# A change to a kernel

A Trainium2 kernel in raw Bass. Each change is traced through the code before it is run; then its result is given, and at the end why.

## The inputs

From the reference program:

~~~python
kernel_name = 'mk_flamingo_gated_d4_seqx_r8_c29ca9'
~~~

The reference program's inputs, by name, type and shape:

~~~text
x: float32 [16, 56, 256]
ctx_512: float32 [16, 1500, 64]
g_xattn: float32 [4]
g_ffn: float32 [4]
L0_xattn_Wq: float32 [256, 256]
L0_xattn_Wkv_expand: float32 [512, 64]
L0_xattn_Wout: float32 [256, 256]
L0_ffn_Wg: float32 [16, 256]
L0_ffn_W1: float32 [16, 176, 256]
L0_ffn_W2: float32 [16, 256, 176]
L0_ffn_W3: float32 [16, 176, 256]
L0_ffn_W1s: float32 [352, 256]
L0_ffn_W2s: float32 [256, 352]
L0_ffn_W3s: float32 [352, 256]
L1_xattn_Wq: float32 [2048, 256]
L1_xattn_w_kc_q: float32 [16, 128, 192]
L1_xattn_w_kc_kv: float32 [16, 128, 64]
L1_xattn_W_qr: float32 [16, 192, 64]
L1_xattn_W_kr: float32 [16, 64, 64]
L1_xattn_Wo: float32 [256, 2048]
L1_ffn_weight: float8_e4m3fn [256, 256]
L1_ffn_weight_scale: float32 []
L1_ffn_input_scale: bfloat16 []
L2_xattn_Wq: float32 [2048, 256]
L2_xattn_w_kc_q: float32 [16, 128, 192]
L2_xattn_w_kc_kv: float32 [16, 128, 64]
L2_xattn_W_qr: float32 [16, 192, 64]
L2_xattn_W_kr: float32 [16, 64, 64]
L2_xattn_Wo: float32 [256, 2048]
L2_ffn_router_w: float32 [256, 8]
L2_ffn_gate_w: float32 [8, 256, 512]
L2_ffn_up_w: float32 [8, 256, 512]
L2_ffn_down_w: float32 [8, 512, 256]
L3_xattn_Wq: float32 [2048, 256]
L3_xattn_w_kc_q: float32 [16, 128, 192]
L3_xattn_w_kc_kv: float32 [16, 128, 64]
L3_xattn_W_qr: float32 [16, 192, 64]
L3_xattn_W_kr: float32 [16, 64, 64]
L3_xattn_Wo: float32 [256, 2048]
L3_ffn_router_w: float32 [16, 256]
L3_ffn_expert_bias: float32 [16]
L3_ffn_gate_proj: float32 [16, 256, 224]
L3_ffn_up_proj: float32 [16, 256, 224]
L3_ffn_down_proj: float32 [16, 224, 256]
~~~

## The kernel

This version passes the check below. Parts that the changes do not touch are left out, as marked.

~~~python
from contextlib import ExitStack
import numpy as np
import concourse.bass as bass
from concourse import mybir
FP32 = mybir.dt.float32
F32R = mybir.dt.float32r
BF16 = mybir.dt.bfloat16
U8 = mybir.dt.uint8
I32 = mybir.dt.int32
ALU = mybir.AluOpType
ACT = mybir.ActivationFunctionType
AX = mybir.AxisListType
B, S, H, L, D = 16, 56, 256, 1500, 64
NH, K, CQ = 16, 128, 192
T = B * S
NT = T // 128
KC = H // 128
HALF = T // 2
NP = NH // 2
KP = 125
NC = L // KP
SB = 500
NS = L // SB
CG = NC // NS
CQH = CQ // 2
EPS = 1e-5
FP8_MAX = 448.0
HH = NH // 2
UNITS = NC
PAIRS = UNITS // 2
# ... lines 31 to 36 stand in the diff
    def mark(self, ins):
        self.n += 1
        ins.then_inc(self.sem, 1)
    def link(self, ins):
        self.mark(ins)
        self.eng.wait_ge(self.sem, self.n)
class Semaphores:
    EACH = 40
    def __init__(self, nc, stack):
        self.sets = [[stack.enter_context(nc.semaphore(f"set{i}_{n}")) for n in range(self.EACH)] for i in range(2)]
        self.used, self.turn = [0, 0], 0
    def start(self):
        self.turn = 1 - self.turn
        self.used[self.turn] = 0
    def take(self):
        n = self.used[self.turn]
        self.used[self.turn] = n + 1
        return self.sets[self.turn][n]
    def clear_earlier(self, sp):
        for sem in self.sets[1 - self.turn][:self.used[1 - self.turn]]:
            sp.sem_clear(sem)
class Stage:
# ... lines 59 to 66 left out
    def sb(self, name, shape, dt=FP32):
        return self.stack.enter_context(self.nc.sbuf_tensor(f"{self.name}_{name}", shape, dt))
    def sem(self, name):
        if not self.started:
            self.started = True
            self.semaphores.start()
        return self.semaphores.take()
# ... lines 74 to 77 left out
def load_inputs(nc, G):
    with Stage(nc, "load") as st:
        loaded, k0_done, tanh_done = st.sem("loaded"), st.sem("k0_done"), st.sem("tanh_done")
        k0 = st.sb("k0", [128, T])
        with nc.Block() as block:
            @block.sync
            def _(sp):
                Stage.semaphores.clear_earlier(sp)
                for dst, src in ((G["x"][:, :, :], G["x_in"]), (G["ident"][:, :], G["ident_in"]),
                                 (G["v0"][:, :, :], G["ctx0N"]), (k0[0:64, :], G["ctx0T"]), (k0[64:128, :], G["ctx0T"]),
                                 (G["gate"][:, 0:4], G["g_xattn"].broadcast_to([128, 4])),
                                 (G["gate"][:, 4:8], G["g_ffn"].broadcast_to([128, 4]))):
                    sp.dma_start(dst, src).then_inc(loaded, 16)
            @block.scalar
            def _(act):
                act.wait_ge(loaded, 112)
                act.activation(G["tanh"][:, :], G["gate"][:, :], ACT.Tanh).then_inc(tanh_done, 1)
            @block.vector
            def _(dve):
                dve.wait_ge(loaded, 112)
                dve.tensor_copy(G["k0"][:, 0, :], k0[:, :]).then_inc(k0_done, 1)
                dve.wait_ge(k0_done, 1)
                dve.tensor_tensor(G["k0"][:, 1, :], k0[:, :], G["k0"][:, 0, :].bitcast(FP32),
                                  ALU.subtract).then_inc(k0_done, 1)
class Rotation:
    def __init__(self, G, st):
        self.G = G
# ... lines 105 to 109 left out
        self.tables = st.sem("tables")
        self.in_n = [st.sem(f"in_n{u}") for u in range(2)]
        self.sin_n, self.cos_n, self.sum_n, self.turned, self.hi_t, self.lo_t = (
            st.sem(n) for n in ("sin_n", "cos_n", "sum_n", "turned", "hi_t", "lo_t"))
# ... lines 114 to 134 left out
    def sines(self, pool, i, m, u, first):
# ... lines 136 to 138 left out
        pool.tensor_tensor(self.cm[:], self.cn[:, u], self.sinN[:, :].unsqueeze(1).broadcast_to([KP, 2, NC * D]),
                           ALU.mult).then_inc(self.sin_n, 1)
    def cosines(self, dve, m, u):
        dve.wait_ge(self.sin_n, m + 1)
        dve.tensor_tensor(self.cn[:, u], self.cn[:, u], self.cosN[:, :].unsqueeze(1).broadcast_to([KP, 2, NC * D]),
                          ALU.mult).then_inc(self.cos_n, 1)
    def sums(self, dve, m, u, first):
# ... lines 146 to 151 left out
        for e in range(2):
            dve.tensor_tensor(cr[:, :, :, e], cn[:, :, :, e], cm[:, :, :, 1 - e], ALU.add).then_inc(self.sum_n, 1)
    def turn(self, pe, m, g, first):
        pe.wait_ge(self.sum_n, 2 * m + 2)
        if not first:
            pe.wait_ge(self.lo_t, 3 * m + g)
        for c in range(CG):
            last = pe.transpose(self.G["PS"][7][:, KP * c:KP * c + KP],
                                self.cr[:, CG * g + c].rearrange("p b d -> p (b d)"), self.G["ident"][0:KP, 0:KP])
        last.then_inc(self.turned, 1)
    def turned_highs(self, act, m, u, g):
# ... lines 163 to 165 left out
        act.activation(self.hi[:, u, SB * g:SB * g + SB], self.G["PS"][7][:, 0:SB], ACT.Copy).then_inc(self.hi_t, 1)
    def turned_lows(self, dve, m, u, g):
        dve.wait_ge(self.hi_t, 3 * m + g + 1)
        o = slice(SB * g, SB * g + SB)
        dve.tensor_tensor(self.lo[:, u, o], self.G["PS"][7][:, 0:SB], self.hi[:, u, o].bitcast(FP32),
                          ALU.subtract).then_inc(self.lo_t, 1)
# ... lines 172 to 188 left out
def normalise(nc, G, name, W=None):
    x, xT, PS, ident = G["x"], G["xT"], G["PS"], G["ident"]
    with Stage(nc, name) as st:
        stats, mv = st.sb("stats", [128, NT, 6]), st.sb("mv", [128, NT, 2])
        ve, sd, r, t = (st.sb(n, [128, NT]) for n in ("ve", "sd", "r", "t"))
        xn = st.sb("xn", [128, NT, H])
        chain, var_ready, sqrt_done, xn_ready, tr_done, copied = (
            st.sem(n) for n in ("chain", "var_ready", "sqrt_done", "xn_ready", "tr_done", "copied"))
        weights_in = st.sem("weights_in")
        with nc.Block() as block:
            @block.sync
            def _(sp):
                Stage.semaphores.clear_earlier(sp)
                if W:
                    W.load(sp, weights_in)
                    W.wait(sp, weights_in)
            @block.vector
            def _(dve):
                c = Count(dve, chain)
                for i in range(NT):
                    c.mark(dve.bn_stats(stats[:, i, :], x[:, i, :]))
                for i in range(NT):
                    dve.wait_ge(chain, i + 1)
                    c.mark(dve.bn_aggr(mv[:, i, :], stats[:, i, :]))
                dve.wait_ge(chain, c.n)
                dve.tensor_scalar(ve[:, :], mv[:, :, 1], EPS, None, ALU.add).then_inc(var_ready, 1)
                dve.wait_ge(sqrt_done, 1)
                c.link(dve.reciprocal(r[:, :], sd[:, :]))
                c.link(dve.tensor_tensor(t[:, :], r[:, :], r[:, :], ALU.mult))
                c.link(dve.tensor_tensor(t[:, :], t[:, :], ve[:, :], ALU.mult))
                c.link(dve.tensor_scalar(t[:, :], t[:, :], -0.5, 1.5, ALU.mult, ALU.add))
                c.link(dve.tensor_tensor(r[:, :], r[:, :], t[:, :], ALU.mult))
                for i in range(NT):
                    dve.tensor_scalar(xn[:, i, :], x[:, i, :], mv[:, i, 0:1], r[:, i:i + 1],
                                      ALU.subtract, ALU.mult).then_inc(xn_ready, 1)
            @block.scalar
            def _(act):
                act.wait_ge(var_ready, 1)
                act.activation(sd[:, :], ve[:, :], ACT.Sqrt).then_inc(sqrt_done, 1)
                for i in range(NT):
                    act.wait_ge(tr_done, i + 1)
                    act.activation(xT[:, :, 128 * i:128 * i + 128],
                                   PS[i][:, 0:256].rearrange("p (k n) -> p k n", k=KC), ACT.Copy).then_inc(copied, 1)
            @block.tensor
            def _(pe):
                for i in range(NT):
                    pe.wait_ge(xn_ready, i + 1)
                    for k in range(KC):
                        last = pe.transpose(PS[i][:, 128 * k:128 * k + 128], xn[:, i, 128 * k:128 * k + 128],
                                            ident[:, :])
                    last.then_inc(tr_done, 1)
def fold_small(nc, G, W, A, Bm):
    PS = G["PS"]
    wq, wk, wv, wo = (W[n] for n in ("wq", "wk", "wv", "wo"))
    with Stage(nc, "fold0") as st:
        a_ready, b_ready, a_done, b_done = (st.sem(n) for n in ("a_ready", "b_ready", "a_done", "b_done"))
        with nc.Block() as block:
            @block.sync
            def _(sp):
                Stage.semaphores.clear_earlier(sp)
            @block.tensor
            def _(pe):
                for g in range(4):
                    for h in range(4 * g, 4 * g + 4):
                        for k in range(KC):
                            o = (k * 4 + h % 4) * D
                            last = pe.matmul(PS[g][:, o:o + D], wq[:, h, 128 * k:128 * k + 128], wk[:, h, :],
                                             start=True, stop=True)
                    last.then_inc(a_ready, 1)
                for g in range(4):
                    for h in range(4 * g, 4 * g + 4):
                        o = h % 4 // 2 * H
                        last = pe.matmul(PS[4 + g][h % 2 * 64:h % 2 * 64 + 64, o:o + H], wv[:, h, :], wo[:, h, :],
                                         start=True, stop=True)
                    last.then_inc(b_ready, 1)
            @block.scalar
            def _(act):
                for g in range(4):
                    act.wait_ge(a_ready, g + 1)
                    act.activation(A[:, :, 4 * g:4 * g + 4, :],
                                   PS[g][:, :].rearrange("p (k h d) -> p k h d", k=KC, h=4),
                                   ACT.Copy).then_inc(a_done, 1)
            @block.vector
            def _(dve):
                for g in range(4):
                    dve.wait_ge(b_ready, g + 1)
                    dve.tensor_copy(Bm[:, 2 * g:2 * g + 2, :],
                                    PS[4 + g][:, :].rearrange("p (h n) -> p h n", h=2)).then_inc(b_done, 1)
def fold_latent(nc, G, l, W, A, Bm, Q=None, N=None):
    PS = G["PS"]
    rotated = Q is not None
    wq, wqr, wkr, wv, wo, wc = (W[n] for n in ("wq", "wqr", "wkr", "wv", "wo", "wc"))
    with Stage(nc, f"fold{l}") as st:
        M = None if rotated else st.sb("M", [K, NH, D])
        Nn = N if rotated else st.sb("N", [CQH, 2, NH, D])
        n_ready, b_ready, m_ready, a_ready = (st.sem(n) for n in ("n_ready", "b_ready", "m_ready", "a_ready"))
        n_done, b_done, m_done, a_high, a_done = (
            st.sem(n) for n in ("n_done", "b_done", "m_done", "a_high", "a_done"))
        with nc.Block() as block:
            @block.sync
            def _(sp):
                Stage.semaphores.clear_earlier(sp)
# ... lines 291 to 333 left out
            def _(act):
                for g in range(4):
                    act.wait_ge(n_ready, g + 1)
                    act.activation(Nn[:, :, 4 * g:4 * g + 4, :],
                                   PS[g][0:CQH, :].rearrange("p (c h d) -> p c h d", c=2, h=4),
                                   ACT.Copy).then_inc(n_done, 1)
                if rotated:
                    for h in range(NH):
                        act.wait_ge(a_ready, h + 1)
                        act.activation(Q[:, 0, h, :, :], PS[h % 4][:, 0:KC * CQ].rearrange("p (k q) -> p k q", k=KC),
                                       ACT.Copy).then_inc(a_high, 1)
                    return
                for g in range(2):
                    act.wait_ge(m_ready, g + 1)
                    act.activation(M[:, 8 * g:8 * g + 8, :], PS[g][:, :].rearrange("p (h d) -> p h d", h=8),
                                   ACT.Copy).then_inc(m_done, 1)
                for g in range(4):
                    act.wait_ge(a_ready, g + 1)
                    act.activation(A[:, :, 4 * g:4 * g + 4, :],
                                   PS[4 + g][:, :].rearrange("p (k h d) -> p k h d", k=KC, h=4),
                                   ACT.Copy).then_inc(a_done, 1)
            @block.vector
            def _(dve):
                for g in range(4):
                    dve.wait_ge(b_ready, g + 1)
                    dve.tensor_copy(Bm[:, 2 * g:2 * g + 2, :],
                                    PS[4 + g][:, :].rearrange("p (h n) -> p h n", h=2)).then_inc(b_done, 1)
                if rotated:
                    for h in range(NH):
                        dve.wait_ge(a_high, h + 1)
                        dve.tensor_tensor(Q[:, 1, h, :, :],
                                          PS[h % 4][:, 0:KC * CQ].rearrange("p (k q) -> p k q", k=KC),
                                          Q[:, 0, h, :, :].bitcast(FP32), ALU.subtract).then_inc(a_done, 1)
QUERY_GROUPS = [(2 * m + o, e) for e in range(2) for m in range(NP // 2) for o in range(2)]
HALF_STORES = NP // 2 * 16
def queries(nc, G, l, A, q_all):
    PS, xT = G["PS"], G["xT"]
    with Stage(nc, f"q{l}") as st:
        q_ready, hi_done, lo_done = (st.sem(n) for n in ("q_ready", "hi_done", "lo_done"))
# ... lines 373 to 375 left out
            def _(pe):
                for n, (p, e) in enumerate(groups):
                    if n >= 4:
                        pe.wait_ge(lo_done, 2 * (n - 3))
                    for k in range(KC):
                        last = pe.matmul(PS[n % 4][:, 0:HALF],
                                         A[:, k, 2 * p:2 * p + 2, :].rearrange("p h d -> p (h d)"),
                                         xT[:, k, HALF * e:HALF * e + HALF], start=k == 0, stop=k == KC - 1)
                    last.then_inc(q_ready, 1)
# ... lines 385 to 389 left out
                def _(sp):
                    Stage.semaphores.clear_earlier(sp)
def store_queries(block, G, l, q_all, groups, lo_done):
    @block.sync
    def _(sp):
        Stage.semaphores.clear_earlier(sp)
        store_groups(sp, G, l, q_all, groups, lo_done)
# ... lines 397 to 416 left out
def split_queries(block, PS, q_all, groups, q_ready, hi_done, lo_done):
# ... lines 418 to 422 left out
    def _(act):
        for n, (p, e) in enumerate(groups):
            act.wait_ge(q_ready, n + 1)
            for odd in range(2):
                src, hi, _ = places(n, p, e, odd)
                act.activation(hi, src, ACT.Copy).then_inc(hi_done, 1)
    @block.vector
    def _(dve):
        for n, (p, e) in enumerate(groups):
            dve.wait_ge(hi_done, 2 * n + 2)
            for odd in range(2):
                src, hi, lo = places(n, p, e, odd)
                dve.tensor_tensor(lo, src, hi.bitcast(FP32), ALU.subtract).then_inc(lo_done, 1)
def rotated_queries(nc, G, Q, N, q_all):
    PS, xT = G["PS"], G["xT"]
    with Stage(nc, "q2") as st:
# ... lines 439 to 441 left out
        x_high, x_split = st.sem("x_high"), st.sem("x_split")
        tables, big_ready, mul_done, rot_done, q_ready, hi_done, lo_done = (
            st.sem(n) for n in ("tables", "big_ready", "mul_done", "rot_done", "q_ready", "hi_done", "lo_done"))
        units = [(p, e, odd) for p, e in QUERY_GROUPS for odd in range(2)]
        with nc.Block() as block:
            @block.sync
            def _(sp):
                Stage.semaphores.clear_earlier(sp)
                sp.dma_start(cos[:, :, :], G["cosQ"]).then_inc(tables, 16)
                sp.dma_start(sin[:, :, :], G["sinQ"]).then_inc(tables, 16)
                store_groups(sp, G, 2, q_all, [(p, e) for p, e, odd in units if not odd], lo_done)
# ... lines 453 to 490 left out
            def _(act):
                act.activation(xh[:, :, :], xT[:, :, :], ACT.Copy).then_inc(x_high, 1)
                for g in range(len(units) // 2):
                    act.wait_ge(q_ready, 2 * g + 2)
                    for odd in range(2):
                        src, hi, _ = places(g, odd)
                        act.activation(hi, src, ACT.Copy).then_inc(hi_done, 1)
# ... lines 498 to 527 left out
            def _(pool):
                for u in range(len(units)):
                    pool.wait_ge(mul_done, 4 * u + 4)
                    pool.tensor_tensor(tc[:, u % 4], tc[:, u % 4], ts[:, u % 2], ALU.add).then_inc(rot_done, 1)
def attend_short(nc, G, q_all, ctxT):
    PS, ident, k0, v0 = G["PS"], G["ident"], G["k0"], G["v0"]
# ... lines 534 to 536 left out
    with Stage(nc, "att0") as st:
# ... lines 538 to 544 left out
        pad_done = st.sem("pad_done")
        mask_in, s_ready, masked, maxed, centred, exp_done, summed, inverted = (
            st.sem(n) for n in ("mask_in", "s_ready", "masked", "maxed", "centred", "exp_done", "summed", "inverted"))
        t_ready, t_copied, o_ready, o_scaled, c_ready, c_copied, placed = (
            st.sem(n) for n in ("t_ready", "t_copied", "o_ready", "o_scaled", "c_ready", "c_copied", "placed"))
# ... lines 550 to 558 left out
        with nc.Block() as block:
            @block.sync
            def _(sp):
                Stage.semaphores.clear_earlier(sp)
                sp.dma_start(mask[:, :, :], G["mask0"]).then_inc(mask_in, 16)
                rot.load_tables(sp)
                def step(i, m, u, first, fresh):
                    rot.load(sp, m, u, fresh)
                    if not first:
                        rot.store_values(sp, m - 1)
                    if not fresh:
                        rot.store_turned(sp, m - 2, u)
                pairs(sp, step)
                rot.store_values(sp, LAST)
                for u in range(2):
                    rot.store_turned(sp, LAST - 1 + u, u)
            @block.tensor
            def _(pe):
# ... lines 577 to 587 left out
                def step(m):
# ... lines 589 to 600 left out
                    for s in range(2):
# ... lines 602 to 608 left out
                        last.then_inc(o_ready, 1)
# ... lines 610 to 630 left out
            def _(dve):
                dve.wait_ge(mask_in, 16)
                dve.wait_ge(rot.tables, 64)
                def step(i, m, u, first, fresh):
                    for s in range(2):
                        n = 2 * m + s + 1
                        dve.wait_ge(s_ready, n)
                        dve.tensor_tensor(p[s], PS[s][:, 0:NT * S].rearrange("p (t k) -> p t k", t=NT),
                                          mask[:, :, :], ALU.add).then_inc(masked, 1)
# ... lines 640 to 642 left out
                        dve.tensor_tensor(p[s], p[s], mx[:, s, :].unsqueeze(2).broadcast_to([128, NT, S]),
                                          ALU.subtract).then_inc(centred, 1)
                    rot.cosines(dve, m, u)
                    for s in range(2):
                        n = 2 * m + s + 1
                        dve.wait_ge(exp_done, n)
                        dve.tensor_reduce(rs[:, s, :], p[s], AX.X, ALU.add).then_inc(summed, 1)
                        dve.wait_ge(summed, n)
                        dve.reciprocal(rs[:, s, :], rs[:, s, :]).then_inc(inverted, 1)
                    if not first:
                        rot.turned_lows(dve, m - 1, 1 - u, 0)
                    for s in range(2):
                        n = 2 * m + s + 1
                        dve.wait_ge(inverted, n)
                        dve.wait_ge(o_ready, n)
                        dve.tensor_tensor(oc[:, s, 0:NT, :], PS[4 + s][:, 0:NT * D].rearrange("p (t d) -> p t d", t=NT),
                                          rs[:, s, :].unsqueeze(2).broadcast_to([128, NT, D]),
                                          ALU.mult).then_inc(o_scaled, 1)
# ... lines 661 to 669 left out
            def _(act):
                def step(i, m, u, first, fresh):
# ... lines 672 to 674 left out
                    for s in range(2):
                        for g, (a, z) in enumerate(((0, W0), (W0, T))):
                            act.wait_ge(t_ready, 2 * (2 * m + s) + g + 1)
                            act.activation(pT[:, s, a:z], PS[2 + g][0:S, 0:z - a], ACT.Copy).then_inc(t_copied, 1)
# ... lines 679 to 691 left out
            def _(pool):
                pool.memset(oc[:, :, NT, :], 0.0).then_inc(pad_done, 1)
                pool.memset(pw[:, :, NT * S:], 0.0).then_inc(pad_done, 1)
                pool.wait_ge(rot.tables, 64)
                def place(m):
                    for s in range(2):
                        pool.wait_ge(c_copied, 2 * (2 * m + s) + 2)
                        for odd in range(2):
                            place_context(pool, ctxT, cT[:, s], (2 * m + s) * S, odd, placed)
                            pool.wait_ge(placed, 2 * (2 * m + s) + odd + 1)
                def step(i, m, u, first, fresh):
                    rot.sines(pool, i, m, u, first)
                    if not first:
                        pool.wait_ge(rot.sin_n, m + 1)
                        place(m - 1)
                pairs(pool, step)
                place(LAST)
def copy_context(act, bank, cT, odd, c_copied):
    n = (NT + 1 - odd) // 2
    tiles = cT.rearrange("p h s -> p (h s)").rearrange("p (t r) -> p t r", r=128)
    act.activation(tiles[:, odd:NT:2, :], bank[64 * odd:64 * odd + D, 0:128 * n].rearrange("p (t r) -> p t r", r=128),
                   ACT.Copy).then_inc(c_copied, 1)
# ... lines 714 to 716 left out
def attend_long(nc, G, l, ctxT):
    PS = G["PS"]
    with Stage(nc, f"att{l}") as st:
# ... lines 720 to 724 left out
        two, acc, one = st.sb("two", [KP, 3, 2, HALF]), st.sb("acc", [KP, 2, 2, HALF]), st.sb("one", [KP, 64])
# ... lines 726 to 728 left out
        kl_in, v_in, m_in, rs_in = ([st.sem(f"{n}{s}") for s in range(2)] for n in ("kl_in", "v_in", "m_in", "rs_in"))
        ones, st_ready, exp_done, pv_done, mx_ready, mx_done, paired, gathered = (
            st.sem(n) for n in ("ones", "st_ready", "exp_done", "pv_done", "mx_ready", "mx_done", "paired", "gathered"))
        nm_ready, nt_ready, high_done, cu_done, sums_ready, sm_done, sum_out, sum_in, inverted, rs_out, placed = (
            st.sem(n) for n in ("nm_ready", "nt_ready", "high_done", "cu_done", "sums_ready", "sm_done", "sum_out",
                                "sum_in", "inverted", "rs_out", "placed"))
        last_inverted, last_placed = st.sem("last_inverted"), st.sem("last_placed")
# ... lines 736 to 755 left out
        with nc.Block() as block:
# ... lines 757 to 813 left out
            def _(pe):
# ... lines 815 to 834 left out
                def turn(s, b):
                    pe.wait_ge(nm_ready, b + 1)
                    if not known(b, 2):
                        pe.wait_ge(sm_done, b - 1)
                    pe.matmul(PS[SUMMED][0:NT, 0:128], nm[:, s % 2, :], G["ident"][:, :],
                              start=True, stop=True).then_inc(nt_ready, 1)
# ... lines 841 to 883 left out
            def _(dve):
# ... lines 885 to 891 left out
                def pair(b, p):
# ... lines 893 to 898 left out
                    dve.tensor_tensor(two[:, p % 3], ex[:, a], ex[:, a + 1], ALU.add).then_inc(paired, 1)
                def invert(s, b):
# ... lines 901 to 903 left out
                    dve.reciprocal(rout[:, s % 2, :], rin[:, s % 2, :]).then_inc(inverted, 1)
# ... lines 905 to 923 left out
                dve.reciprocal(rsb[:, 1, :], PS[SUMMED][:, 0:HALF]).then_inc(last_inverted, 1)
                dve.wait_ge(last_inverted, 1)
                dve.wait_ge(pv_done, UNITS * B)
                dve.tensor_tensor(ctxT[:, :, (B - 1) * S:B * S], PS[WEIGHED][:, 0:HALF].rearrange("p (h s) -> p h s", s=S),
                                  rsb[:, 1, :].rearrange("p (h s) -> p h s", s=S), ALU.mult).then_inc(last_placed, 1)
            @block.scalar
            def _(act):
# ... lines 931 to 938 left out
                def numerators(s, b):
# ... lines 940 to 942 left out
                    act.activation(cu[:, s % 2, :], PS[WEIGHED][:, 0:HALF], ACT.Copy).then_inc(cu_done, 1)
                def row_sums(b):
# ... lines 945 to 947 left out
                    act.activation(sm[:, :], PS[SUMMED][:, 0:HALF], ACT.Copy).then_inc(sm_done, 1)
                def high(s, b):
# ... lines 950 to 952 left out
                    act.activation(nmh[:, s % 2, :], PS[SUMMED][0:NT, 0:128],
                                   ACT.Copy).then_inc(high_done, 1)
# ... lines 955 to 967 left out
            def _(pool):
# ... lines 969 to 971 left out
                pool.memset(one[:, :], 1.0).then_inc(ones, 1)
                def gather(b, n):
                    a = acc[:, b % 2]
                    pool.wait_ge(paired, PAIRS * b + n // 2 * 2 + 2)
                    if n == 1 and b >= 2:
                        pool.wait_ge(sums_ready, b - 1)
                    if n > 1:
                        pool.wait_ge(gathered, GATHERS * b + n - 1)
                    pool.tensor_tensor(a, two[:, 0] if n == 1 else a, two[:, n % 3], ALU.add).then_inc(gathered, 1)
                def place(b):
                    s = b % 2
                    pool.wait_ge(rs_in[s], b // 2 * 32 + 32)
                    pool.wait_ge(cu_done, b + 1)
                    c, r = (m[:, s, :].rearrange("p (h s) -> p h s", s=S) for m in (cu, rsb))
                    pool.tensor_tensor(ctxT[:, :, b * S:b * S + S], c, r, ALU.mult).then_inc(placed, 1)
                pool.wait_ge(ones, 2)
                for b in range(B):
                    for n in range(1, PAIRS if b < B - 1 else PAIRS - 2):
                        gather(b, n)
# ... lines 991 to 999 stand in the diff
                Stage.semaphores.clear_earlier(sp)
                if l == 0:
                    sp.wait_ge(G["kvn_out"], B // 2 * 32)
                    for u in range(2):
# ... lines 1004 to 1020 stand in the diff
        wr, tie = st.sb("wr", [128, KC, E]), st.sb("tie", [128, E * E])
        bias = st.sb("bias", [128, E])
        lg, e, key = st.sb("lg", [128, NT, E]), st.sb("e", [128, NT, E]), st.sb("key", [128, NT, E])
        gt, eq = st.sb("gt", [128, NT, E * E]), st.sb("eq", [128, NT, E * E])
        rank, z = st.sb("rank", [128, NT, E]), st.sb("z", [128, NT])
        comb, combT = st.sb("comb", [128, NT, rows]), st.sb("combT", [rows, T])
        in_w, lg_ready, to_exp, exp_done, chain, comb_ready, tr_ready, tr_copied, stored = (
            st.sem(n) for n in ("in_w", "lg_ready", "to_exp", "exp_done", "chain", "comb_ready", "tr_ready",
                                "tr_copied", "stored"))
        loads = [(wr[:, :, :], G[f"L{l}_router"]), (tie[:, :], G[f"tie{E}"])]
        if kind == "renormalised":
            loads.append((bias[:, :], G["L3_bias"].broadcast_to([128, E])))
        with nc.Block() as block:
            @block.sync
            def _(sp):
                Stage.semaphores.clear_earlier(sp)
                for dst, src in loads:
                    sp.dma_start(dst, src).then_inc(in_w, 16)
                sp.wait_ge(tr_copied, 2)
                halves = ((0, E), (E, rows)) if rows > E else ((0, E // 2), (E // 2, E))
                for a, z in halves:
                    sp.dma_start(G["comb"][a:z, :], combT[a:z, :]).then_inc(stored, 16)
                sp.wait_ge(stored, 32)
            @block.tensor
            def _(pe):
                pe.wait_ge(in_w, 16 * len(loads))
                for t in range(NT):
                    for k in range(KC):
                        last = pe.matmul(PS[0][:, t * E:t * E + E], xT[:, k, 128 * t:128 * t + 128], wr[:, k, :],
                                         start=k == 0, stop=k == KC - 1)
                last.then_inc(lg_ready, 1)
                pe.wait_ge(comb_ready, 1)
                for t in range(NT):
                    last = pe.transpose(PS[1 + t // 4][0:rows, t % 4 * 128:t % 4 * 128 + 128], comb[:, t, :],
                                        ident[:, :])
                    if t in (3, NT - 1):
                        last.then_inc(tr_ready, 1)
            @block.scalar
            def _(act):
                act.wait_ge(to_exp, 1)
                act.activation(e[:, :, :], (lg if kind == "sigmoid" else e)[:, :, :], ACT.Exp,
                               scale=-1.0 if kind == "sigmoid" else 1.0).then_inc(exp_done, 1)
                for g, (a, b) in enumerate(((0, 512), (512, T))):
                    act.wait_ge(tr_ready, g + 1)
                    act.activation(combT[:, a:b], PS[1 + g][0:rows, 0:b - a], ACT.Copy).then_inc(tr_copied, 1)
            @block.vector
            def _(dve):
                c = Count(dve, chain)
# ... lines 1069 to 1072 left out
                if kind == "renormalised":
                    c.link(dve.tensor_tensor(lg[:, :, :], logits, bias[:, :].unsqueeze(1).broadcast_to(wide), ALU.add))
                else:
                    c.link(dve.tensor_copy(lg[:, :, :], logits))
                if kind == "sigmoid":
                    dve.engine_nop().then_inc(to_exp, 1)
                    dve.wait_ge(exp_done, 1)
                    c.link(dve.tensor_scalar(e[:, :, :], e[:, :, :], 1.0, None, ALU.add))
                    c.link(dve.reciprocal(e[:, :, :], e[:, :, :]))
                    values = e
                else:
                    c.link(dve.tensor_reduce(z[:, :], lg[:, :, :], AX.X, ALU.max))
                    dve.tensor_tensor(e[:, :, :], lg[:, :, :], z[:, :].unsqueeze(2).broadcast_to(wide),
                                      ALU.subtract).then_inc(to_exp, 1)
# ... lines 1087 to 1092 left out
                dve.wait_ge(chain, c.n)
                c.link(dve.tensor_tensor(eq[:, :, :], eq[:, :, :], tie[:, :].unsqueeze(1).broadcast_to([128, NT, E * E]),
                                         ALU.mult))
                c.link(dve.tensor_tensor(gt[:, :, :], gt[:, :, :], eq[:, :, :], ALU.add))
# ... lines 1097 to 1104 left out
                if kind == "sigmoid":
                    dve.tensor_tensor(comb[:, :, 0:E], e[:, :, :], rank[:, :, :], ALU.mult).then_inc(comb_ready, 1)
# ... lines 1107 to 1111 left out
                dve.tensor_tensor(comb[:, :, 0:E], key[:, :, :], z[:, :].unsqueeze(2).broadcast_to(wide),
                                  ALU.mult).then_inc(comb_ready, 1)
def experts(nc, G, l, chunks, group_rows, groups_per_expert, W):
    PS, xT, x, ident = G["PS"], G["xT"], G["x"], G["ident"]
    GU = 2 * KC * 128
    groups = 128 // group_rows
    with Stage(nc, f"moe{l}") as st:
# ... lines 1119 to 1125 left out
        w_in = [st.sem(f"w_in{s}") for s in range(2)]
        cb_in = [st.sem(f"cb_in{s}") for s in range(2)]
        x_high, x_split, gu_high, gu_split, d_high, d_split = (
            st.sem(n) for n in ("x_high", "x_split", "gu_high", "gu_split", "d_high", "d_split"))
        gu_ready, silu_done, comb_done, h_made, h_high, h_split, d_done = (
            st.sem(n) for n in ("gu_ready", "silu_done", "comb_done", "h_made", "h_high", "h_split", "d_done"))
        o_copied, tr_ready, x_done = (st.sem(n) for n in ("o_copied", "tr_ready", "x_done"))
        weights_in = st.sem("weights_in")
# ... lines 1134 to 1145 left out
        with nc.Block() as block:
# ... lines 1147 to 1167 left out
            def _(pe):
# ... lines 1169 to 1203 left out
                for t in range(NT):
                    if t == 0:
                        pe.wait_ge(o_copied, 2 * KC)
                    if t >= 4:
                        pe.wait_ge(x_done, t - 3)
# ... lines 1209 to 1213 left out
            def _(act):
                def gu_part(i, s):
                    act.wait_ge(w_in[s], i * 16 + 16)
                    act.activation(w[:, s, 0, 0:GU], raw[:, s, 0:GU], ACT.Copy).then_inc(gu_high, 1)
                def d_part(i, s):
                    act.activation(w[:, s, 0, GU:], raw[:, s, GU:], ACT.Copy).then_inc(d_high, 1)
                def chunk(i, s, first, more):
                    c = 2 * i + s
                    for e in range(2):
# ... lines 1223 to 1232 left out
                        act.activation(h[:, s, 0, e, :], hf[:, e, :], ACT.Copy).then_inc(h_high, 1)
                gu_part(0, 0)
                act.activation(xs[:, 0], xT[:, :, :], ACT.Copy).then_inc(x_high, 1)
# ... lines 1236 to 1238 left out
                for e in range(2):
                    act.activation(oT[:, 0, HALF * e:HALF * e + HALF], PS[4 + e][:, 0:HALF],
                                   ACT.Copy).then_inc(o_copied, 1)
            @block.gpsimd
            def _(pool):
                def chunk(i, s, first, more):
                    pool.wait_ge(cb_in[s], i * 32 + 32)
                    for e in range(2):
                        n = 2 * (2 * i + s) + e
                        pool.wait_ge(silu_done, n + 1)
                        pool.tensor_tensor(sc[:, e, :], sg[:, e, :], cb[:, s, HALF * e:HALF * e + HALF],
                                           ALU.mult).then_inc(comb_done, 1)
                emit(pool, chunk)
            @block.vector
            def _(dve):
                def gu_part(c, s):
                    dve.wait_ge(gu_high, c + 1)
                    dve.tensor_tensor(w[:, s, 1, 0:GU], raw[:, s, 0:GU], w[:, s, 0, 0:GU].bitcast(FP32),
                                      ALU.subtract).then_inc(gu_split, 1)
                def d_part(c, s):
                    dve.wait_ge(d_high, c + 1)
                    dve.tensor_tensor(w[:, s, 1, GU:], raw[:, s, GU:], w[:, s, 0, GU:].bitcast(FP32),
                                      ALU.subtract).then_inc(d_split, 1)
                def chunk(i, s, first, more):
                    c = 2 * i + s
                    for e in range(2):
                        n = 2 * c + e
                        dve.wait_ge(comb_done, n + 1)
                        dve.tensor_tensor(hf[:, e, :], PS[2 * e + 1][:, 0:HALF], sc[:, e, :],
                                          ALU.mult).then_inc(h_made, 1)
# ... lines 1269 to 1271 left out
                        dve.tensor_tensor(h[:, s, 1, e, :], hf[:, e, :], h[:, s, 0, e, :].bitcast(FP32),
                                          ALU.subtract).then_inc(h_split, 1)
                gu_part(0, 0)
                dve.wait_ge(x_high, 1)
                dve.tensor_tensor(xs[:, 1], xT[:, :, :], xs[:, 0].bitcast(FP32), ALU.subtract).then_inc(x_split, 1)
# ... lines 1277 to 1281 left out
                for t in range(NT):
                    dve.wait_ge(tr_ready, t + 1)
                    dve.scalar_tensor_tensor(x[:, t, :], PS[t % 4][:, 0:H], G["tanh"][:, 4 + l:5 + l], x[:, t, :],
                                             ALU.mult, ALU.add).then_inc(x_done, 1)
def quantised_linear(nc, G, W):
    PS, xT, x = G["PS"], G["xT"], G["x"]
    with Stage(nc, "fp8") as st:
# ... lines 1289 to 1294 left out
        weights_in, in_w, chain, w_ready, q_ready, o_ready, x_done = (
            st.sem(n) for n in ("weights_in", "in_w", "chain", "w_ready", "q_ready", "o_ready", "x_done"))
        with nc.Block() as block:
            @block.sync
            def _(sp):
                Stage.semaphores.clear_earlier(sp)
                sp.dma_start(w8[:, :, :], G["L1_w8"]).then_inc(in_w, 16)
                sp.dma_start(s16[:, :], G["L1_in_scale"].broadcast_to([128, 1])).then_inc(in_w, 16)
                sp.dma_start(ws[:, :], G["L1_w_scale"].broadcast_to([128, 1])).then_inc(in_w, 16)
                W.load(sp, weights_in)
                W.wait(sp, weights_in)
            @block.vector
            def _(dve):
                c = Count(dve, chain)
                dve.wait_ge(in_w, 48)
                c.link(dve.tensor_copy(sf[:, :], s16[:, :]))
                c.link(dve.reciprocal(rs[:, :], sf[:, :]))
                c.link(dve.tensor_tensor(sw[:, :], sf[:, :], ws[:, :], ALU.mult))
                c.link(dve.tensor_tensor(sw[:, :], sw[:, :], G["tanh"][:, 5:6], ALU.mult))
                c.link(dve.tensor_scalar(y[:, :, :], xT[:, :, :], rs[:, :], FP8_MAX, ALU.mult, ALU.min))
                c.link(dve.tensor_scalar(y[:, :, :], y[:, :, :], -FP8_MAX, None, ALU.max))
                c.link(dve.tensor_scalar(step[:, :, :].bitcast(I32), y[:, :, :].bitcast(I32), 0x7F800000, None,
                                         ALU.bitwise_and))
                c.link(dve.tensor_scalar(step[:, :, :], step[:, :, :], 2.0 ** -6, 1.5 * 2.0 ** 20, ALU.max, ALU.mult))
                c.link(dve.tensor_tensor(y[:, :, :], y[:, :, :], step[:, :, :], ALU.add))
                dve.tensor_tensor(q[:, :, :], y[:, :, :], step[:, :, :], ALU.subtract).then_inc(q_ready, 1)
                c.link(dve.tensor_copy(wi[:, :, :], w8[:, :, :]))
                c.link(dve.tensor_scalar(wm[:, :, :], wi[:, :, :], 0x7F, 20, ALU.bitwise_and, ALU.logical_shift_left))
                c.link(dve.tensor_scalar(wm[:, :, :], wm[:, :, :], 0x40000000, None, ALU.bitwise_or))
                c.link(dve.tensor_scalar(wv[:, :, :], wm[:, :, :].bitcast(FP32), 2.0 ** -8, None, ALU.mult))
                c.link(dve.tensor_scalar(w2[:, :, :], wv[:, :, :], 2.0, -2.0 ** -6, ALU.mult, ALU.add))
                c.link(dve.tensor_tensor(wv[:, :, :], wv[:, :, :], w2[:, :, :], ALU.min))
                c.link(dve.tensor_scalar(wi[:, :, :], wi[:, :, :], 0x80, None, ALU.bitwise_and))
                c.link(dve.tensor_scalar(w2[:, :, :], wi[:, :, :], -1.0 / 64, 1.0, ALU.mult, ALU.add))
                dve.tensor_tensor(wb[:, :, :], wv[:, :, :], w2[:, :, :], ALU.mult).then_inc(w_ready, 1)
                for t in range(NT):
                    dve.wait_ge(o_ready, t + 1)
                    dve.scalar_tensor_tensor(x[:, t, :], PS[t][:, 0:H], sw[:, :], x[:, t, :],
                                             ALU.mult, ALU.add).then_inc(x_done, 1)
            @block.tensor
            def _(pe):
                pe.wait_ge(q_ready, 1)
                pe.wait_ge(w_ready, 1)
                for t in range(NT):
                    for k in range(KC):
                        last = pe.matmul(PS[t][:, 0:H], q[:, k, 128 * t:128 * t + 128], wb[:, k, :],
                                         start=k == 0, stop=k == KC - 1)
                    last.then_inc(o_ready, 1)
# ... lines 1343 to 1353 left out
def program(nc, G, out):
    with ExitStack() as stack:
        def sb(name, shape, dt=FP32):
            return stack.enter_context(nc.sbuf_tensor(name, shape, dt))
# ... lines 1358 to 1363 left out
        G["x"], G["xT"] = sb("x", [128, NT, H]), sb("xT", [128, KC, T])
        G["ident"], G["gate"], G["tanh"] = sb("ident", [128, 128]), sb("gate", [128, 8]), sb("tanh", [128, 8])
        G["PS"] = Banks(stack.enter_context(nc.psum_tensor("banks", [128, 8 * 512], FP32)))
        Stage.semaphores = Semaphores(nc, stack)
        G["qk_in"] = [stack.enter_context(nc.semaphore(f"qk_in{s}")) for s in range(4)]
        G["q_out"] = [stack.enter_context(nc.semaphore(f"q_out{e}")) for e in range(2)]
        G["kvn_out"] = stack.enter_context(nc.semaphore("kvn_out"))
        G["kvt_out"] = [stack.enter_context(nc.semaphore(f"kvt_out{u}")) for u in range(2)]
        for l in range(4):
            attention(nc, G, l)
        feed_forward(nc, G, 3, None)
        with Stage(nc, "store") as st:
            stored = st.sem("stored")
            with nc.Block() as block:
                @block.sync
                def _(sp):
                    Stage.semaphores.clear_earlier(sp)
# ... lines 1381 to 1387 stand in the diff
        E, top, kind, rows, width = MOE[l]
        group_rows = np.gcd(width, 128).item()
        route(nc, G, l, E, top, kind, rows)
        experts(nc, G, l, CHUNKS[l], group_rows, width // group_rows, W)
def attention(nc, G, l):
    with Stage(nc, f"keep{l}") as keep:
        Bm = keep.sb("B", [128, NP, H])
        if l == 0:
            G["k0"], G["v0"] = keep.sb("k0", [128, 2, T], F32R), keep.sb("v0", [S, B, D])
            load_inputs(nc, G)
        else:
            G["kh"], G["qt"] = keep.sb("kh", [128, 4, L], F32R), keep.sb("qt", [128, 4, NH * S], F32R)
            G["top"], G["nm"] = keep.sb("top", [128, 2, NT, NS]), keep.sb("nm", [128, 2, NT])
            G["nmh"] = keep.sb("nmh", [NT, 2, 128], F32R)
        with Stage(nc, f"mats{l}") as st:
            if l == 2:
                Q, N = st.sb("Q", [128, 2, NH, KC, CQ], F32R), st.sb("N", [CQH, 2, NH, D])
            else:
                A = st.sb("A", [128, KC, NH, D])
            with Stage(nc, f"weights{l}") as weights:
                W = FoldWeights(G, weights, l)
                if l:
                    feed_forward(nc, G, l - 1, W)
                normalise(nc, G, f"norma{l}", None if l else W)
# ... lines 1412 to 1438 left out
def laid_out(i):
# ... lines 1440 to 1445 left out
    a = {
        "x_in": c(i["x"].reshape(NT, 128, H).transpose(1, 0, 2)),
# ... lines 1448 to 1459 left out
    HD = H // NH
    wkv = i["L0_xattn_Wkv_expand"]
    a["L0_wq"] = c(i["L0_xattn_Wq"].reshape(NH, HD, H).transpose(1, 0, 2))
# ... lines 1463 to 1502 left out
    arrays, G = {}, {}
    for name, a in laid_out({k: np.asarray(v) for k, v in inputs.items()}).items():
        arrays[f"{name}_dram"] = a
        G[name] = nc.dram_tensor(f"{name}_dram", a.shape, mybir.dt.from_np(a.dtype), kind="ExternalInput").ap()
# ... lines 1507 to 1510 left out
~~~

## The check

Each version is built for the chip and then run in the instruction-level simulator with its race detector on. The run must end, and the outputs must be finite and agree with the reference within bounds. A version can fail by a data race, a semaphore race, a deadlock, NaN or inf, wrong values, a read of memory that it has not written, or a refusal by the build. The simulator fills memory that was never written with NaN and refuses most reads of bytes that still belong to an earlier tile.

## Change 1, to the kernel above

~~~diff
--- before.py
+++ after.py
@@ -31,6 +31,7 @@
 RING = 4
 PIECES = NS * NT
 PARTS = ((0, 0), (0, 1), (1, 0))
+NORMALISED = (0, 1, 3)
 class Count:
     def __init__(self, eng, sem):
         self.eng, self.sem, self.n = eng, sem, 0
@@ -991,9 +992,14 @@
                         if n == 3 and b:
                             place(b - 1)
 def project_out(nc, G, l, Bm, ctxT):
-    PS, x = G["PS"], G["x"]
+    PS, x, xT, ident = G["PS"], G["x"], G["xT"], G["ident"]
+    follows = l in NORMALISED
     with Stage(nc, f"out{l}") as st:
-        o_ready, x_done = st.sem("o_ready"), st.sem("x_done")
+        stats, mv = st.sb("stats", [128, NT, 6]), st.sb("mv", [128, NT, 2])
+        ve, sd, r, t2 = (st.sb(n, [128, NT]) for n in ("ve", "sd", "r", "t"))
+        xn = st.sb("xn", [128, NT, H])
+        o_ready, x_done, chain, var_ready, sqrt_done, xn_ready, tr_done, copied = (
+            st.sem(n) for n in ("o_ready", "x_done", "chain", "var_ready", "sqrt_done", "xn_ready", "tr_done", "copied"))
         with nc.Block() as block:
             @block.sync
             def _(sp):
@@ -1004,17 +1010,58 @@
                         sp.wait_ge(G["kvt_out"][u], B // 4 * 32)
             @block.tensor
             def _(pe):
+                def turn(t):
+                    pe.wait_ge(xn_ready, t + 1)
+                    for k in range(KC):
+                        last = pe.transpose(PS[t][:, 128 * k:128 * k + 128], xn[:, t, 128 * k:128 * k + 128], ident[:, :])
+                    last.then_inc(tr_done, 1)
                 for t in range(NT):
                     for h in range(NP):
                         last = pe.matmul(PS[t][:, 0:H], ctxT[:, h, 128 * t:128 * t + 128], Bm[:, h, :],
                                          start=h == 0, stop=h == NP - 1)
                     last.then_inc(o_ready, 1)
+                    if follows and t >= 2:
+                        turn(t - 2)
+                if follows:
+                    turn(NT - 2)
+                    turn(NT - 1)
             @block.vector
             def _(dve):
+                c = Count(dve, chain)
                 for t in range(NT):
+                    one = slice(t, t + 1)
                     dve.wait_ge(o_ready, t + 1)
                     dve.scalar_tensor_tensor(x[:, t, :], PS[t][:, 0:H], G["tanh"][:, l:l + 1], x[:, t, :],
                                              ALU.mult, ALU.add).then_inc(x_done, 1)
+                    if not follows:
+                        continue
+                    dve.wait_ge(x_done, t + 1)
+                    c.link(dve.bn_stats(stats[:, t, :], x[:, t, :]))
+                    c.link(dve.bn_aggr(mv[:, t, :], stats[:, t, :]))
+                    dve.tensor_scalar(ve[:, one], mv[:, t, 1:2], EPS, None, ALU.add).then_inc(var_ready, 1)
+                    dve.wait_ge(sqrt_done, t + 1)
+                    c.link(dve.reciprocal(r[:, one], sd[:, one]))
+                    c.link(dve.tensor_tensor(t2[:, one], r[:, one], r[:, one], ALU.mult))
+                    c.link(dve.tensor_tensor(t2[:, one], t2[:, one], ve[:, one], ALU.mult))
+                    c.link(dve.tensor_scalar(t2[:, one], t2[:, one], -0.5, 1.5, ALU.mult, ALU.add))
+                    c.link(dve.tensor_tensor(r[:, one], r[:, one], t2[:, one], ALU.mult))
+                    dve.tensor_scalar(xn[:, t, :], x[:, t, :], mv[:, t, 0:1], r[:, one],
+                                      ALU.subtract, ALU.mult).then_inc(xn_ready, 1)
+            @block.scalar
+            def _(act):
+                if not follows:
+                    return
+                def copy(t):
+                    act.wait_ge(tr_done, t + 1)
+                    act.activation(xT[:, :, 128 * t:128 * t + 128],
+                                   PS[t][:, 0:KC * 128].rearrange("p (k n) -> p k n", k=KC), ACT.Copy).then_inc(copied, 1)
+                for t in range(NT):
+                    act.wait_ge(var_ready, t + 1)
+                    act.activation(sd[:, t:t + 1], ve[:, t:t + 1], ACT.Sqrt).then_inc(sqrt_done, 1)
+                    if t >= 3:
+                        copy(t - 3)
+                for t in range(NT - 3, NT):
+                    copy(t)
 def route(nc, G, l, E, top, kind, rows):
     PS, xT, ident = G["PS"], G["xT"], G["ident"]
     with Stage(nc, f"route{l}") as st:
@@ -1381,7 +1428,8 @@
                     sp.dma_start(out, G["x"][:, :, :]).then_inc(stored, 16)
                     sp.wait_ge(stored, 16)
 def feed_forward(nc, G, l, W):
-    normalise(nc, G, f"normf{l}")
+    if l not in NORMALISED:
+        normalise(nc, G, f"normf{l}")
     if l == 1:
         quantised_linear(nc, G, W)
     else:
~~~

### Trace

1. The diff, hunk by hunk.
- Hunk 1: adds `NORMALISED = (0, 1, 3)`.
- Hunk 2: `project_out` binds `xT`, `ident`, `follows`; allocates `stats` [128,7,6], `mv` [128,7,2], `ve`, `sd`, `r`, `t2` [128,7], `xn` [128,7,256]; takes six more semaphores.
- Hunk 3, PE: `turn(t)` transposes `xn[:, t]` into `PS[t][:, 0:256]`, incrementing `tr_done`.
- Hunk 3, DVE: a per-tile layer norm after each `x` update, using `chain`, `var_ready`, `sqrt_done`, `xn_ready`.
- Hunk 3, ACT: a new block with Sqrt per tile and `copy(t)` from `PS[t]` to `xT`.
- Hunk 4: `feed_forward` skips `normalise` for l = 0, 1, 3.

Constants: T = 896, NT = 7, KC = 2, NP = 8.

2. Hunks 1 and 4: does every feed-forward still get its normalised `xT`? `attention(l)` calls `feed_forward(nc, G, l - 1, W)` for l = 1..3, and `program` calls `feed_forward(nc, G, 3, None)`. `project_out(l)` updates `x` with `G["tanh"][:, l:l + 1]`, the attention gate, so it precedes feed-forward l. For l = 0, 1, 3 the new code writes all seven 128-column slices of `xT`. For l = 2 `follows` is false and `normf2` still runs. The call of `project_out` is in lines 1412 to 1438, left out. In the printed lines between it and `feed_forward`, the `keep` and `mats` stages only allocate, and `FoldWeights(G, weights, l)` is not printed. `x` and `xT` belong to `program` and outlive the stage. The removed call had `W=None`, so no weight load goes with it, and all its waits were on its own stage's semaphores.

3. Semaphore sets. Eight are taken, against `EACH = 40`. `start()` flips `turn` at each stage's first `sem`, and `clear_earlier` clears the other set. With `normf{l}` gone, the next stage is `fp8` or `route{l}`; each opens with `Stage.semaphores.clear_earlier(sp)`, which clears the eight of `out{l}`. `out{l}` itself takes the set that the attention stage cleared at its start. Alternation holds whatever the number of stages. For l = 2, six semaphores are taken, never incremented, and cleared at zero.

4. Space. New bytes per partition: 168 + 56 + 4 × 28 + 7168 = 7504, allocated for l = 2 as well. The attention stage's own buffers are released by then; the sizes still live are in left-out lines, so no total can be formed.

5. DVE same-engine dependencies, tile t.
- `bn_stats` reads `x[:, t, :]`, just written: `dve.wait_ge(x_done, t + 1)` stands between them.
- `bn_aggr` reads `stats` after a `c.link`; the `ve` instruction reads `mv` after a `c.link`.
- `ve[:, one]` carries only `var_ready`, yet `t2 * ve` reads it on DVE. Is it ordered? ACT waits `var_ready >= t + 1`, its Sqrt increments `sqrt_done`, and DVE waits `sqrt_done >= t + 1` before `reciprocal`. The chain through ACT covers it.
- `r` and `t2` pass through five links. The last link precedes the `xn` instruction, whose pointer scalars `mv[:, t, 0:1]` and `r[:, one]` are both fp32.

`chain` counts 7 per tile: 7 after t = 0, 28 after t = 3, 49 after t = 6. One engine increments it and waits after each increment. Each tile touches only its own column, so no buffer is reused across tiles.

6. PSUM bank t, three users in turn. The projection writes `PS[t][:, 0:256]`, DVE reads it after `o_ready >= t + 1`, and `turn(t)` overwrites the same columns. Can the transpose meet DVE's read? `pe.wait_ge(xn_ready, t + 1)` follows the `xn` instruction, which DVE issues only after `x_done >= t + 1`, the completion of that read. ACT's `copy(t)` waits `tr_done >= t + 1`, attached to the second transpose. The Trainium skill, "TensorE: Matmul & The Clock Gate", states that matmuls start and end in program order and that a transpose is a matmul, so the first is complete too. Nothing writes bank t after that in this stage. Concurrent work lies in other banks: while ACT copies bank 0 at its trip t = 3, DVE is at bank 3 or 4. Each accumulation group of eight matmuls closes before a `turn` is issued, and in another bank, so the written-bits are undisturbed.

7. Is there a wait cycle? PE order: mm0, mm1, mm2, turn0, mm3, turn1, mm4, turn2, mm5, turn3, mm6, turn4, turn5, turn6. ACT order: s0, s1, s2, s3, copy0, s4, copy1, s5, copy2, s6, copy3, copy4, copy5, copy6.
- First trips: mm0 to mm2 have no waits. DVE tile 0 needs `o_ready` 1 and s0, which needs `var_ready` 1; `xn_ready` becomes 1 and turn0 runs.
- Middle: DVE tile 4 needs mm4, behind turn1 (`xn_ready` 2, met after tile 1). It needs s4, behind copy0 (`tr_done` 1, met by turn0).
- Last: tile 6 needs mm6, behind turn3 (`xn_ready` 4), and s6, behind copy2 (`tr_done` 3, turn2, which needs `xn_ready` 3). turn5 and turn6 need 6 and 7, and copy6 needs `tr_done` 7.

Every wait points to an earlier tile, or to an earlier step of the same tile. The turns run in order 0..6, so `tr_done` = t + 1 identifies tile t, and all counts end at 7 from a single engine each.

8. Other accesses to `xT` and `xn`. `xn[:, t]` is written before `xn_ready` and read after. The matmuls read `ctxT` and `Bm`, not `xT`, and the SP block only clears semaphores and waits. Earlier readers of `xT` are in the query stages; the next are in `route` or `fp8`, in later blocks. `copied` is not awaited, so the order to the next reader rests on the block end; the Stage exit is in left-out lines 59 to 66, and the removed `normalise` used that boundary for the same write.

9. Operand legality. Transposes are fp32 [128,128] from SBUF into PSUM, 256 columns within a 512-column bank. ACT reads PSUM and writes SBUF, [128,2,128] on both sides. The small DVE operands are [128,1] fp32 from partition 0, so two SBUF inputs share a quadrant. For l = 2 the scalar body returns with no instruction; how the builder treats an empty body, the Trainium skill does not say, and the printed lines show no check against it.

10. Values. Per column: `ve` = variance + EPS, `r` = 1/sqrt, refined by r × (1.5 − 0.5 × r² × ve), then (x − mean) × r. `mv[:, t, 1:2]` is the element that `mv[:, :, 1]` gave for tile t. The input is the updated `x`, as `normf` read it, so the arithmetic is the same element for element.

11. Forecast. No fault follows from the printed lines: semaphores are single-sourced, waits are acyclic, and values are unchanged. The riskiest new access is the transpose over `PS[t]` after DVE's read, closed by `pe.wait_ge(xn_ready, t + 1)` behind `dve.wait_ge(x_done, t + 1)`. The residual risk lies in left-out lines: the SBUF total with 7504 more bytes, then the empty scalar body for l = 2. The version is expected to pass.

Verdict before the run: it passes the check (chance of passing: 88 in 100).

### Result

The version passed the check. It also gave the right result on a Trainium2 chip.

## Why change 1 passed

A near version failed with a data race:

~~~text
PsumBankConflict: PSUM bank conflict (core 0): Activation READ(banks) and the earlier PE WRITE(banks) both use PSUM bank 7, partitions 0-31, and nothing orders them: the earlier instruction is PE instruction #738 and engine Activation is only synchronized with PE instructions through #736.
Prior Instruction I-2158 :  PE Matmult out=[dt.float32@banks_set+3968:[[4096, 128], [1, 128]]] in=[dt.float32@ident_set:[[128, 128], [1, 128]], dt.float32@out0_xn_set+384:[[1792, 128], [1, 128]]] start_tensor_calc=True stop_tensor_calc=True is_transpose=True tile_size=(128, 128) tile_position=(0, 0)  update:S[set0_6]++1
[cut]
~~~

From that version to this one:

~~~diff
--- before.py
+++ after.py
@@ -1013,9 +1013,6 @@
                 def turn(t):
                     pe.wait_ge(xn_ready, t + 1)
-                    if t >= 2:
-                        pe.wait_ge(copied, t - 1)
                     for k in range(KC):
-                        o = (t % 2 * KC + k) * 128
-                        last = pe.transpose(PS[7][:, o:o + 128], xn[:, t, 128 * k:128 * k + 128], ident[:, :])
+                        last = pe.transpose(PS[t][:, 128 * k:128 * k + 128], xn[:, t, 128 * k:128 * k + 128], ident[:, :])
                     last.then_inc(tr_done, 1)
                 for t in range(NT):
@@ -1057,8 +1054,6 @@
                 def copy(t):
                     act.wait_ge(tr_done, t + 1)
-                    o = t % 2 * KC * 128
                     act.activation(xT[:, :, 128 * t:128 * t + 128],
-                                   PS[7][:, o:o + KC * 128].rearrange("p (k n) -> p k n", k=KC), ACT.Copy
-                                   ).then_inc(copied, 1)
+                                   PS[t][:, 0:KC * 128].rearrange("p (k n) -> p k n", k=KC), ACT.Copy).then_inc(copied, 1)
                 for t in range(NT):
                     act.wait_ge(var_ready, t + 1)
~~~

The riskiest place is the PSUM target of the new transposes, since PE writes, DVE reads and ACT reads now overlap in time. The passing version sends tile t to its own bank, `PS[t][:, 128 * k:128 * k + 128]`. There `pe.wait_ge(xn_ready, t + 1)`, behind `dve.wait_ge(x_done, t + 1)`, puts the transpose after DVE's read, and `act.wait_ge(tr_done, t + 1)` covers the last write to that bank.

The near version alternated two halves of `PS[7]`. Its `pe.wait_ge(copied, t - 1)` made turn t wait only for the copy of tile t − 2, which guards the address but not the bank. The message's write starts at 3968 = 7 × 512 + 384, so `o` = 384 with t odd and k = 1; its input `out0_xn_set+384` = 256 + 128 gives t = 1. ACT was synchronized only through #736 against #738, and `copy(1)` and every later copy wait for `tr_done` 2 or more, which this very write raises, so the reader is `copy(0)`, reading columns 0 to 255 after `tr_done` 1 while `turn(1)` wrote columns 256 to 511.

The rule comes from the Trainium skill, "PSUM — Partial Sum Buffer": two engines on one bank × quadrant at once collide even at disjoint columns, with an error status and wrong data on trn2. The message agrees. One bank per tile removes the sharing.

The trace in hindsight. The forecast was right. Step 6 decided it: it followed the three users of bank t in turn and found each ordered by `o_ready`, `xn_ready` and `tr_done`, with no later write to that bank. One remark in step 7 is false: not all counts end at 7, since `chain` ends at 49, as step 5 counted; the verdict does not depend on it. Steps 2 and 4 rested on left-out lines: the call of `project_out` and the SBUF total with 7504 more bytes; step 8 rested on the block end standing in for the unawaited `copied`. Step 9 left the empty scalar body for l = 2 open. The pass settles the space and the empty body, since the build accepted both, and the race detector found no unordered read of `xT`.

To carry over. When a fused stage adds PE transposes that ScalarE copies out while PE goes on to the next tile, check the waits per PSUM bank, not per column range: alternating two halves of one bank leaves the copy of one half unordered against the write of the other.
